# A change to a kernel

A Trainium2 kernel in raw Bass. Each change is traced through the code before it is run; then its result is given, and at the end why.

## The inputs

From the reference program:

~~~python
kernel_name = 'mk_xattn_ffn_d1_seqx_r4_f09b31'
~~~

The reference program's inputs, by name, type and shape:

~~~text
x: float32 [32, 128, 1024]
ctx_4096: float32 [32, 128, 1024]
L0_ffn_A: float32 [64, 16, 1024]
L0_ffn_B: float32 [64, 1024, 16]
L0_ffn_Wr: float32 [64, 1024]
~~~

## The kernel

This version passes the check below. Parts that the changes do not touch are left out, as marked.

~~~python
import concourse.bass as bass
from concourse import mybir
from contextlib import ExitStack
import numpy as np
L = 128
D = 1024
ROWS = 32
CH = 512
NT = CH // L
HALF = L // 2
TOPK = int(2 * np.log(L))
assert TOPK == 9
EXPERTS, RANK, CHOSEN = 64, 16, 16
KR_ALL = EXPERTS * RANK
SCALING = 32.0 / RANK
NC = D // L
AWC = KR_ALL + EXPERTS
GROUPS = ((0, 512), (512, 800), (800, AWC))
LN_EPS = 1e-5
TAKEN = -3.0e38
PLAIN = ("ident", "corr_inv")
SPLIT = ("even_fwd", "even_fwd_v", "odd_fwd", "odd_fwd_v", "even_inv", "odd_inv")
def constant_matrices():
# ... lines 24 to 42 stand in the diff
    odd_inv[HALF:] *= -1
    return dict(ident=np.eye(L), corr_inv=inv, even_fwd=even, even_fwd_v=even_v, odd_fwd=odd,
                odd_fwd_v=odd_v, even_inv=even_inv, odd_inv=odd_inv)
def high_part(a):
    f, e = np.frexp(a)
    return np.ldexp(np.rint(np.ldexp(f, 12)), e - 12)
def constant_arrays():
    m = constant_matrices()
    plain = np.concatenate([m[n] for n in PLAIN], 1).astype(np.float32)
    parts = []
# ... lines 53 to 59 stand in the diff
    fp32r = mybir.dt.float32r
    ALU = mybir.AluOpType
    ACT = mybir.ActivationFunctionType
    stack = ExitStack()
    with stack:
        def sb(name, shape, dt=fp32):
            return stack.enter_context(nc.sbuf_tensor(name, shape, dt))
        def sem(name):
            return stack.enter_context(nc.semaphore(name))
        aw = [sb(f"aw_{p}", [L, NC, AWC], fp32r) for p in ("hi", "lo")]
        bt = [sb(f"bt_{p}", [L, NC, D], fp32r) for p in ("hi", "lo")]
        plain = sb("plain", [L, len(PLAIN), L])
        split = sb("split", [L, 2 * len(SPLIT), L], fp32r)
        sign = sb("sign", [L, 1])
        ident = plain[:, 0, :]
        corr_inv = plain[:, 1, :]
# ... lines 76 to 82 stand in the diff
        qf = sb("qf", [L, CH])
        qs = sb("qs", [L, CH])
        ke_r = sb("ke_r", [L, 2, CH])
        ke_i = sb("ke_i", [L, 2, CH])
        ko_r = sb("ko_r", [L, CH])
        ko_i = sb("ko_i", [L, CH])
# ... lines 89 to 101 stand in the diff
        neg_max = sb("neg_max", [L, NT])
        next8 = sb("next8", [L, NT, 8])
        ninth = sb("ninth", [L, NT, 8])
        w_sum = sb("w_sum", [L, NT])
        w_inv = sb("w_inv", [L, NT])
        stats = sb("stats", [L, 2, 2, 6])
        mv = sb("mv", [L, 2, 2])
        rstd = sb("rstd", [L, 2])
        shift = sb("shift", [L, 2])
        minus_half = sb("minus_half", [L, 1])
        g8a = sb("g8a", [L, 8])
        g8b = sb("g8b", [L, 8])
        g_neg = sb("g_neg", [L, 1])
        g_rest = sb("g_rest", [L, EXPERTS])
        g_mark = sb("g_mark", [L, EXPERTS])
        g_exp = sb("g_exp", [L, EXPERTS])
        gate = sb("gate", [L, EXPERTS])
        g_sum = sb("g_sum", [L, 1])
        g_inv = sb("g_inv", [L, 1])
        out_scale = sb("out_scale", [L, 1])
        bank = [stack.enter_context(nc.psum_tensor(f"bank{b}", [L, 512], fp32)) for b in range(8)]
# ... lines 123 to 133 stand in the diff
        jobs += [(wr_t.rearrange("(c p) e -> p c e", p=L), aw[0][:, :, KR_ALL:], aw[1][:, :, KR_ALL:])]
        for src, dst in ((a_t, aw), (b_t, bt)):
            jobs += [(src[c * L:(c + 1) * L, n:n + CH], dst[0][:, c, n:n + CH], dst[1][:, c, n:n + CH])
                     for c in range(NC) for n in (0, CH)]
        PER_SLOT = -(-(len(jobs) - CONSTANTS) // 4)
        def staged(n):
            v = stage[n % 4]
            return v.rearrange("p (c e) -> p c e", e=EXPERTS) if n == CONSTANTS else v
        def jobs_of(i, s):
            first = CONSTANTS + (2 * i + s) * PER_SLOT
# ... lines 144 to 167 stand in the diff
            sem(n) for n in ("wt_mm", "q_mm", "ke_mm", "t_mm", "we_mm", "wo_mm", "corr_mm", "ko_mm", "out_mm",
                             "h_mm", "y_mm"))
        def after(eng, s, n):
            if not (isinstance(n, int) and n <= 0):
                eng.wait_ge(s, n)
        def alone(eng, s, n):
            if isinstance(n, int):
                eng.wait_ge(s, n)
                return
            with eng.register() as count:
                eng.reg_mov(count, n)
                n = eng.snap(count, min_val=1)
                eng.wait_ge(const_in, 32)
                eng.wait_ge(s, n)
        def iterations(eng, body):
            def peeled(i):
                body(i // 2, i % 2, i < ROWS, 1 <= i <= ROWS, i >= 2, i + 1 < ROWS)
            for i in (0, 1):
                peeled(i)
            with eng.Fori(1, ROWS // 2 - 1) as m:
                body(m, 0, True, True, True, True)
                body(m, 1, True, True, True, True)
            for i in range(ROWS - 2, ROWS + 2):
                peeled(i)
        block = stack.enter_context(nc.Block())
        @block.sync
        def _(sp):
            sp.dma_start(plain[:, :, :], plain_c.rearrange("p (n l) -> p n l", l=L)).then_inc(const_in, 16)
            sp.dma_start(sign[:, :], sign_c).then_inc(const_in, 16)
            def stage_in(n):
                if n >= 4:
# ... lines 199 to 210 stand in the diff
            load_c(0, 1)
# ... lines 212 to 262 stand in the diff
                nc.tensor.matmul(dst, st[0], mv_[0], start=start, stop=False)
                nc.tensor.matmul(dst, st[0], mv_[1], start=False, stop=False)
                return nc.tensor.matmul(dst, st[1], mv_[0], start=False, stop=stop)
            def pair(t):
                return t[0][:, :], t[1][:, :]
            def transposes():
                for h in range(2):
                    for c in range(NC // 2):
                        last = nc.tensor.transpose(P_T[h][:, c * L:(c + 1) * L],
                                                   act_in[:, (4 * h + c) * L:(4 * h + c + 1) * L], ident)
                    last.then_inc(t_mm, 1)
            def h_group(g, j):
                lo, hi = GROUPS[g]
                for c in range(NC):
                    if g == 2 and c % 4 == 0:
                        pe.wait_ge(t_hi, 4 * j + c // 4 + 1)
                        pe.wait_ge(t_lo, 4 * j + c // 4 + 1)
                    last = three(P_H[g][:, 0:hi - lo], (t_op[0][:, c, :], t_op[1][:, c, :]),
                                 (aw[0][:, c, lo:hi], aw[1][:, c, lo:hi]), c == 0, c == NC - 1)
                last.then_inc(h_mm, 1)
            def y_half(h, j):
                for c in range(NC):
                    if h == 0 and c % 4 == 0:
                        pe.wait_ge(t_hi, 4 * j + c // 4 + 3)
                        pe.wait_ge(t_lo, 4 * j + c // 4 + 3)
                    last = three(P_Y[h][:, :], (t_op[0][:, c, :], t_op[1][:, c, :]),
                                 (bt[0][:, c, h * 512:(h + 1) * 512], bt[1][:, c, h * 512:(h + 1) * 512]),
                                 c == 0, c == NC - 1)
# ... lines 291 to 296 stand in the diff
                if isinstance(m, int) and i == 2:
                    pe.wait_ge(hi_staged, len(jobs))
                    pe.wait_ge(lo_staged, len(jobs) - CONSTANTS)
# ... lines 300 to 345 stand in the diff
                        last.then_inc(corr_mm, 1)
                        if not ffn:
# ... lines 348 to 364 stand in the diff
            def copy(dst, src):
                return nc.scalar.activation(dst, src, ACT.Copy)
            def norm(dst, src, n):
                return nc.scalar.activation(dst, src, ACT.Identity, bias=shift[:, n:n + 1], scale=rstd[:, n:n + 1])
            def split_c_hi(u, s, i):
# ... lines 370 to 388 stand in the diff
                for s in range(2):
# ... lines 390 to 395 stand in the diff
                            if h == 0:
                                if s == 0:
                                    after(act, y_mm, 2 * j)
                                else:
# ... lines 400 to 465 stand in the diff
                pool.wait_ge(c_hi, u + 1)
                tt(c_op[1][:, :], c32[:, s, :], c_op[0][:, :].bitcast(fp32), ALU.subtract).then_inc(c_lo, 1)
            def split_q_lo(u):
                pool.wait_ge(q_hi, u + 1)
                tt(q_op[1][:, :], qf[:, :], q_op[0][:, :].bitcast(fp32), ALU.subtract).then_inc(q_lo, 1)
            def scale_and_shift(n, row, ready, rooted, done):
                alone(pool, ready, row + 1)
                nc.gpsimd.tensor_scalar(rstd[:, n:n + 1], mv[:, n, 1:2], LN_EPS, 1.0, ALU.add, ALU.mult)\
                    .then_inc(rooted, 1)
                pool.wait_ge(rooted, 2 * row + 1)
                tt(rstd[:, n:n + 1], rstd[:, n:n + 1], minus_half[:, :], ALU.pow).then_inc(rooted, 1)
                alone(pool, rooted, 2 * row + 2)
                nc.gpsimd.tensor_scalar(shift[:, n:n + 1], mv[:, n, 0:1], -1.0, rstd[:, n:n + 1],
                                        ALU.mult, ALU.mult).then_inc(done, 1)
            scale_and_shift(0, 0, mv1, rstd1, ln1)
            split_c_lo(0, 0)
            split_q_lo(0)
            def body(m, k, att, back, ffn, more):
                i = 2 * m + k
                j = i - 2
                for s in range(2):
                    u = 2 * i + s
# ... lines 488 to 515 stand in the diff
                            .then_inc(w_ready, 1)
            iterations(pool, body)
        @block.vector
        def _(dve):
            tt = nc.vector.tensor_tensor
            stt = nc.vector.scalar_tensor_tensor
            def statistics(src, n, row, step, done):
                for h in range(2):
                    last = nc.vector.bn_stats(stats[:, n, h, :], src[:, h * 512:(h + 1) * 512])
                last.then_inc(step, 1)
                alone(dve, step, row + 1)
                nc.vector.bn_aggr(mv[:, n, :], stats[:, n, :, :]).then_inc(done, 1)
            def choose_delays(u, corr_):
                alone(dve, corr_mm, u + 1)
                for t in range(NT):
                    last = nc.vector.max(top8[:, t, :], corr_[:, t * L:(t + 1) * L])
                last.then_inc(top_step, 1)
                dve.wait_ge(top_step, 5 * u + 1)
                nc.vector.tensor_scalar(neg_max[:, :], top8[:, :, 0], -1.0, None, ALU.mult)
                for t in range(NT):
                    last = nc.vector.match_replace(rest[:, t, :], top8[:, t, :], corr_[:, t * L:(t + 1) * L], TAKEN)
                last.then_inc(marked8, 1)
                alone(dve, marked8, u + 1)
                for t in range(NT):
                    last = nc.vector.max(next8[:, t, :], rest[:, t, :])
                last.then_inc(top_step, 1)
# ... lines 542 to 544 left out
                for t in range(NT):
                    last = nc.vector.match_replace(rest[:, t, :], ninth[:, t, :], rest[:, t, :], TAKEN)
                last.then_inc(top_step, 1)
                dve.wait_ge(top_step, 5 * u + 4)
                dve.wait_ge(w_exp, u + 1)
                for t in range(NT):
                    last = stt(w[:, t, :], rest[:, t, :], TAKEN, w[:, t, :], ALU.is_equal, ALU.mult,
                               accum_out=w_sum[:, t:t + 1])
                last.then_inc(top_step, 1)
                dve.wait_ge(top_step, 5 * u + 5)
                nc.vector.reciprocal(w_inv[:, :], w_sum[:, :]).then_inc(w_summed, 1)
            def gate_h(g, j):
                lo, hi = GROUPS[g][0] // RANK, min(GROUPS[g][1], KR_ALL) // RANK
                dve.wait_ge(h_mm, 3 * j + 3 - g)
                tt(act_in[:, lo * RANK:hi * RANK].rearrange("p (e r) -> p e r", r=RANK),
                   P_H[g][:, 0:(hi - lo) * RANK].rearrange("p (e r) -> p e r", r=RANK),
                   gate[:, lo:hi].unsqueeze(2).broadcast_to([L, hi - lo, RANK]), ALU.mult).then_inc(gated, 1)
            def gates(j):
# ... lines 563 to 565 left out
                nc.vector.max(g8a[:, :], score).then_inc(gate_step, 1)
                dve.wait_ge(gate_step, 6 * j + 1)
                nc.vector.tensor_scalar(g_neg[:, :], g8a[:, 0:1], -1.0, None, ALU.mult)
                nc.vector.match_replace(g_rest[:, :], g8a[:, :], score, TAKEN).then_inc(gates_marked, 1)
                alone(dve, gates_marked, j + 1)
                nc.vector.max(g8b[:, :], g_rest[:, :]).then_inc(gate_step, 1)
                alone(dve, gate_step, 6 * j + 2)
                nc.vector.match_replace(g_mark[:, :], g8b[:, :], g_rest[:, :], TAKEN).then_inc(gate_step, 1)
                dve.wait_ge(gate_step, 6 * j + 3)
                dve.wait_ge(gate_exp, j + 1)
                stt(gate[:, :], g_mark[:, :], TAKEN, g_exp[:, :], ALU.is_equal, ALU.mult, accum_out=g_sum[:, :])\
                    .then_inc(gate_step, 1)
                dve.wait_ge(gate_step, 6 * j + 4)
# ... lines 579 to 599 stand in the diff
                            half = slice(4 * h, 4 * h + 4)
# ... lines 601 to 663 stand in the diff
    import concourse.bacc as _bacc
    from concourse import mybir as _mybir
    from concourse.bass_utils import run_bass_kernel_spmd as _run
    a = _np.asarray(L0_ffn_A)
    b = _np.asarray(L0_ffn_B)
    plain_c, split_c, sign_c = constant_arrays()
    arrays = {
        "x": _np.ascontiguousarray(x),
        "ctx": _np.ascontiguousarray(ctx_4096),
        "a_t": _np.ascontiguousarray(a.reshape(KR_ALL, D).T),
        "wr_t": _np.ascontiguousarray(_np.asarray(L0_ffn_Wr).T),
        "b_t": _np.ascontiguousarray(b.transpose(0, 2, 1).reshape(KR_ALL, D)),
        "plain_c": plain_c, "split_c": split_c, "sign_c": sign_c,
# ... lines 677 to 680 left out
    args.append(nc.dram_tensor("out", (ROWS, L, D), _mybir.dt.float32, kind="ExternalOutput").ap())
# ... lines 682 to 684 left out
~~~

## The check

Each version is built for the chip and then run in the instruction-level simulator with its race detector on. The run must end, and the outputs must be finite and agree with the reference within bounds. A version can fail by a data race, a semaphore race, a deadlock, NaN or inf, wrong values, a read of memory that it has not written, or a refusal by the build. The simulator fills memory that was never written with NaN and refuses most reads of bytes that still belong to an earlier tile. The race detector takes semaphore waits and drains, with what follows from them, as order. Queue order serves between TensorE's matmuls and transposes, except in the row-tile case below; on another engine it does not order a compute instruction's write after an earlier compute instruction's read, whatever the distance. It also counts as data races, when nothing orders them, two engines on one PSUM bank and 32-partition quadrant, reads included; two matmuls from different row tiles of one tiling mode into one bank and quadrant; and two Pool instructions in which different Q7 cores both read or both write the same 16 partitions, the cores being counted from each operand's start partition. A wait on an engine's compute instruction covers its earlier compute instructions. Most reads of SBUF or PSUM bytes last written under another tensor's name are refused, padding included.

## Change 1, to the kernel above

~~~diff
--- before.py
+++ after.py
@@ -24,19 +24,19 @@
     t = np.arange(L)
     k = np.arange(1, HALF)
     even = np.zeros((L, L))
-    even[:, 0] = 1.0
+    even[:, 0] = np.where(t % 2 == 0, 2.0, 0.0)
     even[:, 1:HALF] = np.cos(2 * np.pi * np.outer(t, k) / L)
-    even[:, HALF] = np.where(t % 2 == 0, 1.0, -1.0)
+    even[:, HALF] = np.where(t % 2 == 0, 0.0, 2.0)
     even[:, HALF + 1:] = -np.sin(2 * np.pi * np.outer(t, k) / L)
     even_v = even.copy()
-    even_v[L - 1, 0] += L
+    even_v[L - 1, [0, HALF]] += L
     theta = np.pi * (2 * np.arange(HALF) + 1) / L
     odd = np.concatenate([np.cos(np.outer(t, theta)), -np.sin(np.outer(t, theta))], 1)
     odd_v = odd.copy()
     odd_v[L - 1] -= odd.sum(0)
     inv = even.T * (2.0 / L)
-    inv[0] /= 2
-    inv[HALF] /= 2
+    inv[0] /= 8
+    inv[HALF] /= 8
     even_inv = inv / 2
     even_inv[HALF + 1:] *= -1
     odd_inv = odd.T / L
@@ -53,7 +53,7 @@
     for n in SPLIT:
         hi = high_part(m[n])
         parts += [hi, high_part(m[n] - hi)]
-    sign = np.where(np.arange(L) < HALF, 1.0, -1.0).astype(np.float32)[:, None]
+    sign = np.where(np.arange(L) <= HALF, 1.0, -1.0).astype(np.float32)[:, None]
     return plain, np.concatenate(parts, 1).astype(np.float32), sign
 def build(nc: bass.Bass, x, ctx, a_t, wr_t, b_t, plain_c, split_c, sign_c, out):
     fp32 = mybir.dt.float32
@@ -76,7 +76,7 @@
         def const(name):
             n = 2 * SPLIT.index(name)
             return split[:, n, :], split[:, n + 1, :]
-        xa = sb("xa", [L, 2, D])
+        xa = sb("xa", [L, D])
         c32 = sb("c32", [L, 2, CH])
         c_op = [sb(f"c_{p}", [L, CH], fp32r) for p in ("hi", "lo")]
         q_op = [sb(f"q_{p}", [L, CH], fp32r) for p in ("hi", "lo")]
@@ -89,13 +89,14 @@
         rest = sb("rest", [L, NT, L])
         w = sb("w", [L, NT, L])
         wt_op = [sb(f"wt_{p}", [L, CH], fp32r) for p in ("hi", "lo")]
-        ze_op = wt_op
+        ze_op = [sb(f"ze_{p}", [L, CH], fp32r) for p in ("hi", "lo")]
         zo_op = [sb(f"zo_{p}", [L, CH], fp32r) for p in ("hi", "lo")]
         we = sb("we", [L, CH])
         we_s = sb("we_s", [L, CH])
         wo = sb("wo", [L, CH])
         wo_s = sb("wo_s", [L, CH])
         res = sb("res", [L, 2, D])
+        y = sb("y", [L, D])
         act_in = sb("act_in", [L, D])
         t_op = [sb(f"t_{p}", [L, NC, L], fp32r) for p in ("hi", "lo")]
         top8 = sb("top8", [L, NT, 8])
@@ -123,11 +124,12 @@
         P_H = bank[0:3]
         P_Y = bank[0:2]
         P_T = bank[3:5]
-        P_KO = bank[3]
+        P_KO, P_WO = bank[3], bank[4]
         P_WT = P_WE = bank[5]
-        P_Q = P_WO = P_OUT = bank[6]
+        P_Q = bank[6]
+        P_OUT = (bank[0], bank[2])
         P_KE = P_CORR = bank[7]
-        stage = [act_in[:, 0:CH], act_in[:, CH:], res[:, 1, 0:CH], res[:, 1, CH:]]
+        stage = [y[:, 0:CH], y[:, CH:], res[:, 1, 0:CH], res[:, 1, CH:]]
         split_flat = split[:, :, :].rearrange("p n l -> p (n l)")
         jobs = [(split_c[:, n:n + CH], split_flat[:, n:n + CH], None) for n in range(0, 2 * len(SPLIT) * L, CH)]
         CONSTANTS = len(jobs)
@@ -144,24 +146,23 @@
             return range(first, min(first + PER_SLOT, len(jobs)))
         const_in = sem("const_in")
         staged_in = [sem(f"staged_in{n}") for n in range(4)]
-        x_in = [sem(f"x_in{p}") for p in range(2)]
+        x_in = sem("x_in")
+        res_in = [sem(f"res_in{p}") for p in range(2)]
         c_in = [sem(f"c_in{p}") for p in range(2)]
-        q_swapped, ke_doubled, ko_doubled = sem("q_swapped"), sem("ke_doubled"), sem("ko_doubled")
-        we_swapped, wo_swapped = sem("we_swapped"), sem("wo_swapped")
-        stored = [sem(f"stored{p}") for p in range(2)]
+        stored = sem("stored")
         zeroed = sem("zeroed")
         q_lo, c_lo, q_terms, e_terms, o_terms = (sem(n) for n in ("q_lo", "c_lo", "q_terms", "e_terms", "o_terms"))
-        ze_lo, zo_lo, w_ready, half_kept = (sem(n) for n in ("ze_lo", "zo_lo", "w_ready", "half_kept"))
+        ze, zo, ze_lo, zo_lo, w_ready = (sem(n) for n in ("ze", "zo", "ze_lo", "zo_lo", "w_ready"))
         ln1, ln2, rstd1, rstd2 = (sem(n) for n in ("ln1", "ln2", "rstd1", "rstd2"))
         hi_staged = sem("hi_staged")
-        q_hi, q_full, c_hi, wt_hi, q_out, ke_out, ko_out = (
-            sem(n) for n in ("q_hi", "q_full", "c_hi", "wt_hi", "q_out", "ke_out", "ko_out"))
-        t_hi, we_out, wo_out, ze_hi, zo_hi, w_exp, ln_out, gate_exp = (
-            sem(n) for n in ("t_hi", "we_out", "wo_out", "ze_hi", "zo_hi", "w_exp", "ln_out", "gate_exp"))
+        q_hi, c_hi, wt_hi, q_swapped, ke_r_out, ke_i_out, ko_out = (
+            sem(n) for n in ("q_hi", "c_hi", "wt_hi", "q_swapped", "ke_r_out", "ke_i_out", "ko_out"))
+        t_hi, we_swapped, wo_swapped, ze_hi, zo_hi, w_exp, ln_out, gate_exp = (
+            sem(n) for n in ("t_hi", "we_swapped", "wo_swapped", "ze_hi", "zo_hi", "w_exp", "ln_out", "gate_exp"))
         lo_staged = sem("lo_staged")
-        mv1, mv2, wt_lo, t_lo, zc, ze, zo, marked8, w_summed, x2 = (
-            sem(n) for n in ("mv1", "mv2", "wt_lo", "t_lo", "zc", "ze", "zo", "marked8", "w_summed", "x2"))
-        real_term, real_terms = sem("real_term"), sem("real_terms")
+        mv1, mv2, wt_lo, t_lo, zc, marked8, w_summed, x2 = (
+            sem(n) for n in ("mv1", "mv2", "wt_lo", "t_lo", "zc", "marked8", "w_summed", "x2"))
+        q_real, e_real, o_real = sem("q_real"), sem("e_real"), sem("o_real")
         gates_marked, gated, result = (sem(n) for n in ("gates_marked", "gated", "result"))
         ln1_step, ln2_step, top_step, gate_step = (sem(n) for n in ("ln1_step", "ln2_step", "top_step", "gate_step"))
         wt_mm, q_mm, ke_mm, t_mm, we_mm, wo_mm, corr_mm, ko_mm, out_mm, h_mm, y_mm = (
@@ -199,12 +200,12 @@
                     sp.wait_ge(hi_staged, n - 3)
                     after(sp, lo_staged, n - 3 - CONSTANTS)
                 sp.dma_start(staged(n), jobs[n][0]).then_inc(staged_in[n % 4], 16)
-            def load_x(row, k):
-                sp.dma_start(xa[:, k, :], x[bass.ds(row, 1), :, :].rearrange("a p d -> (a p) d")).then_inc(x_in[k], 16)
+            def row_of(t, row):
+                return t[bass.ds(row, 1), :, :].rearrange("a p d -> (a p) d")
             def load_c(row, s):
                 sp.dma_start(c32[:, s, :], ctx[bass.ds(row, 1), :, s * CH:(s + 1) * CH]
                              .rearrange("a p d -> (a p) d")).then_inc(c_in[s], 16)
-            load_x(0, 0)
+            sp.dma_start(xa[:, :], row_of(x, 0)).then_inc(x_in, 16)
             load_c(0, 0)
             for n in range(CONSTANTS):
                 stage_in(n)
@@ -212,51 +213,31 @@
             def body(m, k, att, back, ffn, more):
                 i = 2 * m + k
                 if isinstance(m, int):
-                    next_row, done_row = i + 1, i - 2
+                    next_row, last_row, done_row = i + 1, i - 1, i - 2
                 else:
-                    next_row, done_row = sp.snap(i + 1), sp.snap(i - 2)
+                    next_row, last_row, done_row = sp.snap(i + 1), sp.snap(i - 1), sp.snap(i - 2)
                 for s in range(2):
                     u = 2 * i + s
-                    v = u - 1
-                    if s == 1 and more:
-                        after(sp, x2, 2 * i)
-                        after(sp, half_kept, i)
-                        load_x(next_row, 1 - k)
-                    if att:
-                        sp.wait_ge(q_out, u + 1)
-                        after(sp, zc, u)
-                        sp.dma_start(qs[1:HALF, :], qf[HALF + 1:L, :]).then_inc(q_swapped, 16)
-                        sp.dma_start(qs[HALF + 1:L, :], qf[1:HALF, :]).then_inc(q_swapped, 16)
-                        sp.wait_ge(ke_out, u + 1)
-                        sp.dma_start(ke_r[HALF + 1:L, s, :], ke_r[1:HALF, s, :]).then_inc(ke_doubled, 16)
-                        sp.dma_start(ke_i[1:HALF, s, :], ke_i[HALF + 1:L, s, :]).then_inc(ke_doubled, 16)
-                    if (back if s == 0 else att):
-                        after(sp, ze, v)
-                        sp.wait_ge(we_out, v + 1)
-                        sp.dma_start(we_s[1:HALF, :], we[HALF + 1:L, :]).then_inc(we_swapped, 16)
-                        sp.dma_start(we_s[HALF + 1:L, :], we[1:HALF, :]).then_inc(we_swapped, 16)
-                        sp.wait_ge(wo_out, v + 1)
-                        after(sp, zo, v)
-                        sp.dma_start(wo_s[0:HALF, :], wo[HALF:L, :]).then_inc(wo_swapped, 16)
-                        sp.dma_start(wo_s[HALF:L, :], wo[0:HALF, :]).then_inc(wo_swapped, 16)
-                    if att and more:
-                        sp.wait_ge(c_hi, u + 1)
+                    if s == 0 and back:
+                        if isinstance(m, int) and i == 2:
+                            sp.wait_ge(hi_staged, len(jobs))
+                            sp.wait_ge(lo_staged, len(jobs) - CONSTANTS)
+                        after(sp, result, 2 * i - 4)
+                        sp.dma_start(res[:, 1 - k, :], row_of(x, last_row)).then_inc(res_in[1 - k], 16)
+                    if more:
                         sp.wait_ge(c_lo, u + 1)
                         load_c(next_row, s)
-                    if att:
-                        sp.wait_ge(ko_out, u + 1)
-                        sp.dma_start(ko_r[HALF:L, :], ko_r[0:HALF, :]).then_inc(ko_doubled, 16)
-                        sp.dma_start(ko_i[0:HALF, :], ko_i[HALF:L, :]).then_inc(ko_doubled, 16)
+                    if s == 0 and more:
+                        sp.wait_ge(q_hi, 2 * i + 2)
+                        sp.dma_start(xa[:, :], row_of(x, next_row)).then_inc(x_in, 16)
                     if isinstance(m, int) and i < 2:
                         for n in jobs_of(i, s):
                             stage_in(n)
                     if s == 1 and ffn:
                         sp.wait_ge(result, 2 * (i - 1))
-                        sp.dma_start(out[bass.ds(done_row, 1), :, :].rearrange("a p d -> (a p) d"),
-                                     res[:, k, :]).then_inc(stored[k], 16)
+                        sp.dma_start(row_of(out, done_row), y[:, :]).then_inc(stored, 16)
             iterations(sp, body)
-            for k in range(2):
-                sp.wait_ge(stored[k], 16 * (ROWS // 2))
+            sp.wait_ge(stored, 16 * ROWS)
         @block.tensor
         def _(pe):
             def three(dst, st, mv_, start, stop):
@@ -291,6 +272,18 @@
                 last.then_inc(y_mm, 1)
             pe.wait_ge(const_in, 32)
             pe.wait_ge(hi_staged, CONSTANTS)
+            def start_unit(u):
+                pe.wait_ge(c_hi, u + 1)
+                pe.wait_ge(c_lo, u + 1)
+                after(pe, marked8, u)
+                after(pe, w_exp, u)
+                three(P_KE[:, :], const("even_fwd_v"), pair(c_op), True, True).then_inc(ke_mm, 1)
+                pe.wait_ge(q_hi, u + 1)
+                pe.wait_ge(q_lo, u + 1)
+                after(pe, q_real, u)
+                after(pe, q_swapped, u)
+                three(P_Q[:, :], const("even_fwd"), pair(q_op), True, True).then_inc(q_mm, 1)
+            start_unit(0)
             def body(m, k, att, back, ffn, more):
                 i = 2 * m + k
                 j = i - 2
@@ -300,46 +293,57 @@
                 for s in range(2):
                     u = 2 * i + s
                     v = u - 1
+                    z = u - 2
                     prev = back if s == 0 else att
+                    if prev:
+                        pe.wait_ge(w_ready, v + 1)
+                        after(pe, e_real, v)
+                        after(pe, we_swapped, v)
+                        for t in range(NT):
+                            last = nc.tensor.transpose(P_WT[:, t * L:(t + 1) * L], w[:, t, :], ident)
+                        last.then_inc(wt_mm, 1)
                     if ffn:
                         if s == 0:
                             pe.wait_ge(ln_out, j + 1)
                         else:
                             pe.wait_ge(gated, 3 * (j + 1))
                         after(pe, ko_out, u if att else 2 * ROWS)
+                        after(pe, o_real, v if prev else 2 * ROWS)
+                        after(pe, wo_swapped, v if prev else 2 * ROWS)
                         transposes()
-                    if prev:
-                        pe.wait_ge(w_ready, v + 1)
-                        after(pe, we_out, v)
-                        for t in range(NT):
-                            last = nc.tensor.transpose(P_WT[:, t * L:(t + 1) * L], w[:, t, :], ident)
-                        last.then_inc(wt_mm, 1)
-                    if att:
-                        pe.wait_ge(q_hi, u + 1)
-                        pe.wait_ge(q_lo, u + 1)
-                        after(pe, x2, v)
-                        three(P_Q[:, :], const("even_fwd"), pair(q_op), True, True).then_inc(q_mm, 1)
-                        pe.wait_ge(c_hi, u + 1)
-                        pe.wait_ge(c_lo, u + 1)
-                        three(P_KE[:, :], const("even_fwd_v"), pair(c_op), True, True).then_inc(ke_mm, 1)
+                    if back:
+                        pe.wait_ge(ze_hi, z + 1)
+                        pe.wait_ge(ze_lo, z + 1)
+                        pe.wait_ge(zo_hi, z + 1)
+                        pe.wait_ge(zo_lo, z + 1)
+                        if s == 0:
+                            after(pe, result, 2 * j)
+                        if s == 1 and not ffn:
+                            after(pe, x2, z - 1)
+                        three(P_OUT[s][:, :], const("even_inv"), pair(ze_op), True, False)
+                        three(P_OUT[s][:, :], const("odd_inv"), pair(zo_op), False, True).then_inc(out_mm, 1)
                     if prev:
                         pe.wait_ge(wt_hi, v + 1)
                         pe.wait_ge(wt_lo, v + 1)
                         three(P_WE[:, :], const("even_fwd"), pair(wt_op), True, True).then_inc(we_mm, 1)
-                        if att:
-                            pe.wait_ge(q_out, u + 1)
+                        if ffn:
+                            pe.wait_ge(t_hi, 4 * j + 2 * s + 2)
+                            pe.wait_ge(t_lo, 4 * j + 2 * s + 2)
                         else:
-                            pe.wait_ge(x2, v)
+                            after(pe, o_real, v)
+                            after(pe, wo_swapped, v)
                         three(P_WO[:, :], const("odd_fwd"), pair(wt_op), True, True).then_inc(wo_mm, 1)
                     if ffn and s == 0:
                         after(pe, result, 2 * j)
+                        pe.wait_ge(x2, 2 * i - 2 if back else 2 * ROWS)
                         h_group(2, j)
                         h_group(1, j)
                     if ffn and s == 1:
                         y_half(0, j)
                     if att:
                         pe.wait_ge(zc, u + 1)
-                        pe.wait_ge(ke_out, u + 1)
+                        pe.wait_ge(ke_r_out, u + 1)
+                        pe.wait_ge(ke_i_out, u + 1)
                         for t in range(NT):
                             last = nc.tensor.matmul(P_CORR[:, t * L:(t + 1) * L], qf[:, t * L:(t + 1) * L], corr_inv,
                                                     start=True, stop=True)
@@ -348,17 +352,12 @@
                             after(pe, ko_out, u)
                         three(P_KO[:, :], const("odd_fwd_v"), pair(c_op), True, True).then_inc(ko_mm, 1)
                     if ffn and s == 0:
+                        pe.wait_ge(x2, 2 * i - 1 if back else 2 * ROWS)
                         h_group(0, j)
                     if ffn and s == 1:
                         y_half(1, j)
-                    if prev:
-                        pe.wait_ge(ze_hi, v + 1)
-                        pe.wait_ge(ze_lo, v + 1)
-                        pe.wait_ge(zo_hi, v + 1)
-                        pe.wait_ge(zo_lo, v + 1)
-                        pe.wait_ge(wo_out, v + 1)
-                        three(P_OUT[:, :], const("even_inv"), pair(ze_op), True, False)
-                        three(P_OUT[:, :], const("odd_inv"), pair(zo_op), False, True).then_inc(out_mm, 1)
+                    if att and (s == 0 or more):
+                        start_unit(u + 1)
             iterations(pe, body)
         @block.scalar
         def _(act):
@@ -370,19 +369,22 @@
                 act.wait_ge(c_in[s], 16 * (i + 1))
                 after(act, ko_mm, u)
                 copy(c_op[0][:, :], c32[:, s, :]).then_inc(c_hi, 1)
-            def split_q_hi(u, s, i, k):
+            def split_q_hi(u, s, i):
                 act.wait_ge(ln1, i + 1)
                 after(act, corr_mm, u)
-                xs = xa[:, k, s * CH:(s + 1) * CH]
-                norm(qf[:, :], xs, 0).then_inc(q_full, 1)
+                xs = xa[:, s * CH:(s + 1) * CH]
+                norm(qf[:, :], xs, 0)
                 norm(q_op[0][:, :], xs, 0).then_inc(q_hi, 1)
+            def swapped(dst, src):
+                copy(dst[0:HALF, :], src[HALF:L, :])
+                return copy(dst[HALF:L, :], src[0:HALF, :])
             def stage_hi(n):
                 act.wait_ge(staged_in[n % 4], 16 * (n // 4 + 1))
                 copy(jobs[n][1], staged(n)).then_inc(hi_staged, 1)
             for n in range(CONSTANTS):
                 stage_hi(n)
             split_c_hi(0, 0, 0)
-            split_q_hi(0, 0, 0, 0)
+            split_q_hi(0, 0, 0)
             def body(m, k, att, back, ffn, more):
                 i = 2 * m + k
                 j = i - 2
@@ -390,6 +392,15 @@
                     u = 2 * i + s
                     v = u - 1
                     prev = back if s == 0 else att
+                    if att:
+                        act.wait_ge(ke_mm, u + 1)
+                        after(act, e_real, u - 1)
+                        copy(ke_r[0:HALF, s, :], P_KE[0:HALF, :])
+                        copy(ke_r[HALF:L, s, :], P_KE[0:HALF, :]).then_inc(ke_r_out, 1)
+                    if prev:
+                        act.wait_ge(wt_mm, v + 1)
+                        after(act, wo_mm, v)
+                        copy(wt_op[0][:, :], P_WT[:, :]).then_inc(wt_hi, 1)
                     if ffn:
                         for h in range(2):
                             act.wait_ge(t_mm, 4 * j + 2 * s + h + 1)
@@ -400,66 +411,61 @@
                                     act.wait_ge(h_mm, 3 * (j + 1))
                             copy(t_op[0][:, 4 * h:4 * h + 4, :].rearrange("p c l -> p (c l)"), P_T[h][:, :])\
                                 .then_inc(t_hi, 1)
-                    if prev:
-                        act.wait_ge(wt_mm, v + 1)
-                        after(act, out_mm, v)
-                        copy(wt_op[0][:, :], P_WT[:, :]).then_inc(wt_hi, 1)
                     if att:
                         act.wait_ge(q_mm, u + 1)
-                        copy(qf[:, :], P_Q[:, :]).then_inc(q_out, 1)
-                        act.wait_ge(ke_mm, u + 1)
-                        after(act, ze, u - 1)
-                        copy(ke_r[:, s, :], P_KE[:, :])
-                        copy(ke_i[HALF:L, s, :], P_KE[HALF:L, :]).then_inc(ke_out, 1)
+                        after(act, zc, u)
+                        swapped(qs, P_Q).then_inc(q_swapped, 1)
+                        after(act, e_terms, u - 1)
+                        copy(ke_i[0:HALF, s, :], P_KE[HALF:L, :])
+                        nc.scalar.activation(ke_i[HALF:L, s, :], P_KE[HALF:L, :], ACT.Copy, scale=sign[HALF:L, :])\
+                            .then_inc(ke_i_out, 1)
                     if prev:
                         act.wait_ge(we_mm, v + 1)
-                        after(act, ze_lo, v)
-                        copy(we[:, :], P_WE[:, :]).then_inc(we_out, 1)
+                        after(act, ze, v)
+                        swapped(we_s, P_WE).then_inc(we_swapped, 1)
                         act.wait_ge(wo_mm, v + 1)
-                        after(act, zo_lo, v)
-                        copy(wo[:, :], P_WO[:, :]).then_inc(wo_out, 1)
-                    if s == 0 and back:
-                        act.wait_ge(x2, 2 * i - 1)
-                        after(act, stored[1 - k], 16 * (m + k - 1))
-                        copy(res[:, 1 - k, 0:CH], xa[:, 1 - k, 0:CH]).then_inc(half_kept, 1)
+                        after(act, zo, v)
+                        swapped(wo_s, P_WO).then_inc(wo_swapped, 1)
                     if ffn and s == 0:
                         act.wait_ge(gates_marked, j + 1)
                         nc.scalar.activation(g_exp[:, :], P_H[2][:, GROUPS[2][1] - GROUPS[2][0] - EXPERTS:
                                                                  GROUPS[2][1] - GROUPS[2][0]],
                                              ACT.Exp, bias=g_neg[:, :]).then_inc(gate_exp, 1)
+                    if s == 1 and back:
+                        act.wait_ge(ln2, i)
+                        after(act, t_mm, 4 * (j + 1))
+                        norm(act_in[:, :], res[:, 1 - k, :], 1).then_inc(ln_out, 1)
                     if prev:
                         act.wait_ge(ze, v + 1)
+                        after(act, out_mm, v)
                         copy(ze_op[0][:, :], we[:, :]).then_inc(ze_hi, 1)
                         act.wait_ge(zo, v + 1)
                         copy(zo_op[0][:, :], wo[:, :]).then_inc(zo_hi, 1)
+                    if att and (s == 0 or more):
+                        split_q_hi(u + 1, 1 - s, i + s)
                     if att:
                         act.wait_ge(marked8, u + 1)
                         for t in range(NT):
                             last = nc.scalar.activation(w[:, t, :], P_CORR[:, t * L:(t + 1) * L], ACT.Exp,
                                                         bias=neg_max[:, t:t + 1])
                         last.then_inc(w_exp, 1)
-                        act.wait_ge(ko_mm, u + 1)
-                        after(act, zo, u)
-                        copy(ko_r[:, :], P_KO[:, :])
-                        copy(ko_i[HALF:L, :], P_KO[HALF:L, :]).then_inc(ko_out, 1)
                     if att and (s == 0 or more):
                         split_c_hi(u + 1, 1 - s, i + s)
-                        split_q_hi(u + 1, 1 - s, i + s, k if s == 0 else 1 - k)
+                    if att:
+                        act.wait_ge(ko_mm, u + 1)
+                        after(act, o_real, u)
+                        after(act, o_terms, u)
+                        copy(ko_r[0:HALF, :], P_KO[0:HALF, :])
+                        copy(ko_r[HALF:L, :], P_KO[0:HALF, :])
+                        copy(ko_i[0:HALF, :], P_KO[HALF:L, :])
+                        nc.scalar.mul(ko_i[HALF:L, :], P_KO[HALF:L, :], -1.0).then_inc(ko_out, 1)
                     if isinstance(m, int) and i < 2:
                         for n in jobs_of(i, s):
                             stage_hi(n)
-                    if s == 1 and back:
-                        if isinstance(m, int) and i == 1:
-                            act.wait_ge(lo_staged, len(jobs) - CONSTANTS)
-                        act.wait_ge(ln2, i)
-                        after(act, t_mm, 4 * (j + 1))
-                        norm(act_in[:, :], res[:, 1 - k, :], 1).then_inc(ln_out, 1)
             iterations(act, body)
         @block.gpsimd
         def _(pool):
             tt = nc.gpsimd.tensor_tensor
-            for t in (qs[:, :], we_s[:, :], ke_i[:, :, :]):
-                nc.gpsimd.memset(t, 0.0)
             nc.gpsimd.memset(minus_half[:, :], -0.5)
             nc.gpsimd.memset(ninth[:, :, :], TAKEN).then_inc(zeroed, 1)
             def split_c_lo(u, s):
@@ -488,28 +494,35 @@
                     v = u - 1
                     prev = back if s == 0 else att
                     if att:
-                        pool.wait_ge(q_swapped, 32 * (u + 1))
-                        pool.wait_ge(ke_doubled, 32 * (u + 1))
+                        pool.wait_ge(q_swapped, u + 1)
+                        pool.wait_ge(ke_i_out, u + 1)
                         tt(qs[:, :], qs[:, :], ke_i[:, s, :], ALU.mult).then_inc(q_terms, 1)
                     if prev:
-                        pool.wait_ge(we_swapped, 32 * (v + 1))
+                        pool.wait_ge(we_swapped, v + 1)
                         tt(we_s[:, :], we_s[:, :], ke_i[:, 1 - s, :], ALU.mult).then_inc(e_terms, 1)
-                        pool.wait_ge(wo_swapped, 32 * (v + 1))
-                        pool.wait_ge(ko_doubled, 32 * (v + 1))
+                        pool.wait_ge(wo_swapped, v + 1)
+                        pool.wait_ge(ko_out, v + 1)
                         tt(wo_s[:, :], wo_s[:, :], ko_i[:, :], ALU.mult).then_inc(o_terms, 1)
+                    if s == 1 and back:
+                        after(pool, ln_out, i - 1)
+                        scale_and_shift(1, i - 1, mv2, rstd2, ln2)
+                    if prev:
+                        pool.wait_ge(e_real, v + 1)
+                        pool.wait_ge(e_terms, v + 1)
+                        tt(we[:, :], we[:, :], we_s[:, :], ALU.add).then_inc(ze, 1)
+                        pool.wait_ge(o_real, v + 1)
+                        pool.wait_ge(o_terms, v + 1)
+                        tt(wo[:, :], wo[:, :], wo_s[:, :], ALU.add).then_inc(zo, 1)
                         pool.wait_ge(ze_hi, v + 1)
                         tt(ze_op[1][:, :], we[:, :], ze_op[0][:, :].bitcast(fp32), ALU.subtract).then_inc(ze_lo, 1)
                         pool.wait_ge(zo_hi, v + 1)
                         tt(zo_op[1][:, :], wo[:, :], zo_op[0][:, :].bitcast(fp32), ALU.subtract).then_inc(zo_lo, 1)
-                    if s == 1 and back:
-                        after(pool, ln_out, i - 1)
-                        scale_and_shift(1, i - 1, mv2, rstd2, ln2)
                     if s == 1 and more:
                         pool.wait_ge(q_hi, 2 * i + 2)
                         scale_and_shift(0, i + 1, mv1, rstd1, ln1)
                     if att and (s == 0 or more):
+                        split_q_lo(u + 1)
                         split_c_lo(u + 1, 1 - s)
-                        split_q_lo(u + 1)
                     if att:
                         pool.wait_ge(w_summed, u + 1)
                         tt(w[:, :, :], w[:, :, :], w_inv[:, :, None].broadcast_to([L, NT, L]), ALU.mult)\
@@ -579,21 +592,32 @@
                 nc.vector.reciprocal(g_inv[:, :], g_sum[:, :]).then_inc(gate_step, 1)
                 dve.wait_ge(gate_step, 6 * j + 5)
                 nc.vector.tensor_scalar(out_scale[:, :], g_inv[:, :], SCALING, None, ALU.mult).then_inc(gate_step, 1)
+            def add_up(h, j, k):
+                dve.wait_ge(y_mm, 2 * j + h + 1)
+                if h == 0:
+                    dve.wait_ge(gate_step, 6 * j + 6)
+                    after(dve, stored, 16 * j)
+                half = slice(h * 512, (h + 1) * 512)
+                stt(y[:, half], P_Y[h][:, :], out_scale[:, :], res[:, k, half], ALU.mult, ALU.add).then_inc(result, 1)
             def stage_lo(n):
                 _, hi, lo = jobs[n]
                 dve.wait_ge(hi_staged, n + 1)
                 tt(lo, staged(n), hi.bitcast(fp32), ALU.subtract).then_inc(lo_staged, 1)
             dve.wait_ge(const_in, 32)
             dve.wait_ge(zeroed, 1)
-            dve.wait_ge(x_in[0], 16)
-            statistics(xa[:, 0, :], 0, 0, ln1_step, mv1)
+            dve.wait_ge(x_in, 16)
+            statistics(xa, 0, 0, ln1_step, mv1)
             def body(m, k, att, back, ffn, more):
                 i = 2 * m + k
                 j = i - 2
                 for s in range(2):
                     u = 2 * i + s
                     v = u - 1
+                    z = u - 2
                     prev = back if s == 0 else att
+                    if prev:
+                        dve.wait_ge(wt_hi, v + 1)
+                        tt(wt_op[1][:, :], P_WT[:, :], wt_op[0][:, :].bitcast(fp32), ALU.subtract).then_inc(wt_lo, 1)
                     if ffn:
                         for h in range(2):
                             dve.wait_ge(t_hi, 4 * j + 2 * s + h + 1)
@@ -601,63 +625,50 @@
                             tt(t_op[1][:, half, :].rearrange("p c l -> p (c l)"), P_T[h][:, :],
                                t_op[0][:, half, :].rearrange("p c l -> p (c l)").bitcast(fp32), ALU.subtract)\
                                 .then_inc(t_lo, 1)
-                    if prev:
-                        dve.wait_ge(wt_hi, v + 1)
-                        tt(wt_op[1][:, :], P_WT[:, :], wt_op[0][:, :].bitcast(fp32), ALU.subtract).then_inc(wt_lo, 1)
+                    if att:
+                        dve.wait_ge(ke_r_out, u + 1)
+                        dve.wait_ge(q_swapped, u + 1)
+                        tt(qf[:, :], P_Q[:, :], ke_r[:, s, :], ALU.mult).then_inc(q_real, 1)
+                    if prev:
+                        after(dve, ze_lo, v)
+                        dve.wait_ge(we_swapped, v + 1)
+                        tt(we[:, :], P_WE[:, :], ke_r[:, 1 - s, :], ALU.mult).then_inc(e_real, 1)
+                        after(dve, zo_lo, v)
+                        dve.wait_ge(wo_swapped, v + 1)
+                        dve.wait_ge(ko_out, v + 1)
+                        tt(wo[:, :], P_WO[:, :], ko_r[:, :], ALU.mult).then_inc(o_real, 1)
+                    if back:
+                        dve.wait_ge(out_mm, z + 1)
+                        dve.wait_ge(res_in[1 - k], 16 * (m + k))
+                        half = res[:, 1 - k, s * CH:(s + 1) * CH]
+                        tt(half, half, P_OUT[s][:, :], ALU.add).then_inc(x2, 1)
+                    if att:
+                        dve.wait_ge(q_real, u + 1)
+                        dve.wait_ge(q_terms, u + 1)
+                        tt(qf[:, :], qf[:, :], qs[:, :], ALU.add).then_inc(zc, 1)
                     if s == 1 and back:
                         dve.wait_ge(x2, 2 * i)
-                        dve.wait_ge(half_kept, i)
                         after(dve, ln2, i - 1)
                         statistics(res[:, 1 - k, :], 1, i - 1, ln2_step, mv2)
-                    if att:
-                        dve.wait_ge(q_swapped, 32 * (u + 1))
-                        dve.wait_ge(ke_doubled, 32 * (u + 1))
-                        tt(qf[:, :], qf[:, :], ke_r[:, s, :], ALU.mult).then_inc(real_term, 1)
-                        dve.wait_ge(real_term, u + 1)
-                        dve.wait_ge(q_terms, u + 1)
-                        stt(qf[:, :], qs[:, :], sign[:, :], qf[:, :], ALU.mult, ALU.add).then_inc(zc, 1)
-                    if prev:
-                        dve.wait_ge(we_swapped, 32 * (v + 1))
-                        tt(we[:, :], we[:, :], ke_r[:, 1 - s, :], ALU.mult)
-                        dve.wait_ge(wo_swapped, 32 * (v + 1))
-                        dve.wait_ge(ko_doubled, 32 * (v + 1))
-                        tt(wo[:, :], wo[:, :], ko_r[:, :], ALU.mult).then_inc(real_terms, 1)
                     if ffn and s == 0:
                         gates(j)
                         gate_h(2, j)
                     if s == 1 and more:
-                        dve.wait_ge(x_in[1 - k], 16 * (m + k + 1))
+                        dve.wait_ge(x_in, 16 * (i + 2))
                         dve.wait_ge(ln1, i + 1)
-                        statistics(xa[:, 1 - k, :], 0, i + 1, ln1_step, mv1)
-                    if prev:
-                        dve.wait_ge(real_terms, v + 1)
-                        dve.wait_ge(e_terms, v + 1)
-                        stt(we[:, :], we_s[:, :], sign[:, :], we[:, :], ALU.mult, ALU.add).then_inc(ze, 1)
-                        dve.wait_ge(o_terms, v + 1)
-                        stt(wo[:, :], wo_s[:, :], sign[:, :], wo[:, :], ALU.mult, ALU.add).then_inc(zo, 1)
+                        statistics(xa, 0, i + 1, ln1_step, mv1)
+                    if ffn and s == 1:
+                        add_up(0, j, k)
                     if att:
                         choose_delays(u, P_CORR)
                     if ffn and s == 0:
                         gate_h(1, j)
                         gate_h(0, j)
                     if ffn and s == 1:
-                        for h in range(2):
-                            dve.wait_ge(y_mm, 2 * j + h + 1)
-                            if h == 0:
-                                dve.wait_ge(gate_step, 6 * j + 6)
-                            half = res[:, k, h * 512:(h + 1) * 512]
-                            stt(half, P_Y[h][:, :], out_scale[:, :], half, ALU.mult, ALU.add).then_inc(result, 1)
+                        add_up(1, j, k)
                     if isinstance(m, int) and i < 2:
                         for n in jobs_of(i, s):
                             stage_lo(n)
-                    if prev:
-                        dve.wait_ge(out_mm, v + 1)
-                        if s == 1:
-                            half = xa[:, k, 0:CH]
-                            tt(half, half, P_OUT[:, :], ALU.add).then_inc(x2, 1)
-                        else:
-                            after(dve, stored[1 - k], 16 * (m + k - 1))
-                            tt(res[:, 1 - k, CH:], xa[:, 1 - k, CH:], P_OUT[:, :], ALU.add).then_inc(x2, 1)
             iterations(dve, body)
 def kernel(x, ctx_4096, L0_ffn_A, L0_ffn_B, L0_ffn_Wr):
     import numpy as _np
~~~

### Trace

1. Diff, hunk by hunk.
- Constants: `even` columns 0 and HALF, `even_v`, `inv[0]`, `inv[HALF]`; `sign` is +1 at row 64.
- Buffers: `xa` loses a slot; `ze_op` and `y` are new; staging uses `y` in place of `act_in`.
- Banks: P_WO to 4, P_Q alone on 6, P_OUT on 0 and 2.
- Semaphores: `x_in` and `stored` become single; `res_in`, `q_real`, `e_real`, `o_real`, `ke_r_out`, `ke_i_out` are new; the `*_swapped` ones count by 1.
- SP: swap DMAs removed; residual row loaded into `res`; output stored from `y`.
- PE: `start_unit`, reordering, P_OUT one unit later (z = u-2).
- ACT: `swapped` copies, mirrored `ke_*` and `ko_*`.
- Pool: memsets removed; now adds `ze` and `zo`.
- DVE: products read PSUM; `add_up` writes `y`.

2. Do the constants still give the same transform? Rows 0 and 64 become 2E and 2O, the even- and odd-time sums. `ke_r` holds 2Ek in both rows, and `ke_i` holds 2Ok in both because sign[64] = +1. Row 0 gives 4(EqEk+OqOk) and row 64 gives 4(OqEk+EqOk). An even output needs 2E'/L, so the factor is 1/(2L). `even.T * (2.0 / L)` is 4/L there, and `/= 8` gives 1/(2L). The L repeated edge values add L/2 to each of E and O, hence L to both columns. In the correlation this is still one constant for all delays. Rows 65 and up give qi·kr − qr·ki, as before. The algebra holds.

3. SBUF bytes per partition.
- aw 69632, bt 65536, plain 1024, split 6144: 142336.
- xa 4096, c32 4096, c_op 4096, q_op 4096, qf+qs 4096: 162816.
- ke 8192, ko 4096, rest 2048, w 2048: 179200.
- wt, ze, zo 12288; we and wo with their swaps 8192: 199680.
- res 8192, y 4096, act_in 4096, t_op 8192: 224256.
- The small ones are 1672, or 1952 if padded to 32 bytes.

The total is at most 226208 against 229376 active bytes. The earlier kernel already needed about 222 KB, above the 208 KiB that remains after a descriptor carveout, so that carveout evidently does not bind here. It fits by at most about 3 KB.

4. Operands. DVE products and `x2` each take one PSUM input, within the Trainium skill's PSUM limit for VectorE. Pool operands are all SBUF. ACT copies move 64 partitions between starts 0 and 64. `scale=sign[HALF:L, :]` is a [64,1] pointer on a Copy, which the ScalarE page allows as a per-partition scale. `sign` reaches ACT by `ke_mm`, which follows `pe.wait_ge(const_in, 32)`. Are rows unwritten now that the memsets are gone? Both halves of `qs`, `we_s`, `ke_i`, `ko_i` are written before their increments, so no.

5. Bank 5. P_WT for v waits `e_real, v` and `we_swapped, v`, the two readers of the last P_WE. P_WE waits `wt_hi` and `wt_lo`. DVE waits `we_swapped` before reading P_WE, so ACT and DVE do not meet. Bank 6: `q_swapped` precedes the DVE read, and `start_unit(u+1)` waits `q_real` and `q_swapped` at u+1. Bank 7: `corr` waits both ke semaphores; the next P_KE waits `marked8` and `w_exp`.

6. Banks 3 and 4. Transposes wait `ko_out, u`, `o_real, v`, `wo_swapped, v`. P_WO in bank 4 then waits `t_hi`/`t_lo` at 4j+2s+2. P_KO in bank 3 follows h_group(2) or y_half(0), which waited for the same counts. Without ffn, P_WO waits `o_real, v` directly. At i=32, s=1 the substitutes are 2*ROWS = 64, the totals.

7. Banks 0 and 2. `x2` counts z+1.
- i=1: first use of both.
- i=2, s=0: `after(pe, result, 0)` is nothing; does the write of bank 0 race with x2 number 1? PE waits `ze_hi` 3, which follows `e_real` 3, a DVE instruction of i=1, s=1, later than that read. Ordered.
- i=10, s=0: result 16 covers P_Y[0] of row 7. h_group(2) waits x2 18, the last reader of bank 2; h_group(0) waits x2 19, the current reader of bank 0.
- i=10, s=1: bank 2 was P_H[2]; `gated` 27 covers DVE and, by `gate_exp`, ACT.
- i=33: x2 64, the total.

Accumulation into one P_OUT is two adjacent groups, start then continue, with no other start in the bank.

8. Operand buffers. ACT writes `ze_op` for v after `out_mm, v`, which is unit z, issued early in the same PE body. `ke_r` slot s held unit u-2, whose last reader is `e_real` number u-1; `ke_i` likewise by `e_terms`. `ko` for u waits `o_real, u` and `o_terms, u`, covering unit u-1. `we` is rewritten after `ze_lo, v`, itself after `ze_hi`. `qs` is rewritten after `zc, u`. DVE overwrites `qf` after `q_swapped`, which follows `q_mm` and thus `q_lo`, Pool's read. Pool's own read of `we_s` waits `e_terms`.

9. Loads. Row i+1 enters `xa` after `q_hi` 2i+2, the last norm of row i. Statistics of row i precede it through `ln1`. DVE waits 16(i+2), the exact load count. `res_in[1-k]` at i=1 is 16, at i=2 is 16 on the other one, at i=3 is 32, at i=32 is 256 (16 odd rows). The load waits result 2i-4, so row i-3 has left the slot. At i=2 it first waits for all staging, because slot 1 was a stage.

10. `y` as stage: its first result write is at i=2, s=1, after `y_mm`, and PE waited for all of `hi_staged` and `lo_staged` at i=2. Later writes wait `stored` 16j, so only one store is in flight and `stored` 512 at the end is exact. `act_in` is no longer staged, so the dropped ACT wait has no object. `out_scale` is rewritten only after h_mm of the next row, which follows `result`.

11. Deadlock trial, middle body. PE w transposes need only body u-1. ACT ke_r, wt_hi, t_hi, then qs and ke_i; Pool q_terms; DVE q_real, e_real, o_real, x2 and zc follow from WE and WO. PE corr comes after h_group(2) and (1), which beyond the waits PE has already passed need only x2 2i-2. ACT g_exp waits for gates, which follow zc. At s=1, `ln2` comes from DVE statistics after zc, then ACT norm, then ze_hi. `split_q_hi(u+1)` at s=1 needs `ln1` i+2, from the x load SP issued at s=0. c_hi waits ko_mm, issued before `start_unit(u+1)`. SP's wait on result at s=1 precedes only the store and next body's loads. No cycle.

12. First and last. Unit 0 is started ahead and unit u+1 only for `att and (s == 0 or more)`, so 64 units. At i=32, s=0 unit 63 is correlated with values; at s=1 z=63 waits ze_hi 64, made at s=0. `x2` reaches 64.

13. No fault was found. The riskiest new access is P_OUT[0] overwriting bank 0; it closes by `after(pe, result, 2 * j)` and, at i=2, by `ze_hi` through `e_real`. What remains is the tight SBUF total, the Copy with a pointer scale, and rounding that now differs between even and odd delays. The forecast is that it passes.

Verdict before the run: it passes the check (chance of passing: 83 in 100).

### Result

The version failed with a data race.

~~~text
RaceCondition: Single-core race (core 0)
WRITE(res) without proper synchronization with prior op WRITE(res) that updates staged_in2 to 144, but this WRITE only waited on staged_in2 >= 128. Both are SDMA packets (numbered per (queue, engine) ring, over the whole run, in the order their producers registered them): prior is packets on HWDGE queue of SP (qSPDynamicHW) engines 0,1,2,3,4,5,6,7,8,9,10,11,12,13,14,15 (#46 on engine 0); current is packets on HWDGE queue of SP (qSPDynamicHW) engines 0,1,2,3,4,5,6,7,8,9,10,11,12,13,14,15 (#48 on engine 0): same ring (engine 0), but no packet from #46 up to (not including) #48 carries DMB or WB, [cut]
Prior Instruction I-163 :  SP DMACopy wait:S[lo_staged]>=28 out=[dt.float32@res_set+1024:[[2048, 128], [1, 512]]] in=[dt.float32@b_t_set+917504:[[1024, 128], [1, 512]]] queue=qSPDynamicHW mode=Copy oob_is_err=True cce_op=AluOpType.bypass single_packet=False ant_dge_precooked=True  update:S[staged_in2]+=16
Current Instruction I-185 :  SP DMACopy out=[dt.float32@res_set+1024:[[2048, 128], [1, 1024]], R64[SP_bcreg0_lo:SP_bcreg0_hi]] in=[dt.float32@x_set:R[SP_tmp_183][[1024, 128], [1, 1024]], R64[SP_bcreg0_lo:SP_bcreg0_hi]] queue=qSPDynamicHW mode=Copy oob_is_err=True cce_op=AluOpType.bypass single_packet=False ant_dge_precooked=True  update:S[res_in1]+=16
~~~

## Trying a fix

The prior write stages job 34: 34 - 3 - 3 gives its lo_staged >= 28, and it is the ninth DMA on staged_in2, hence 144. The current write, which adds to res_in1, is the residual load into res slot 1 at i = 2, and had waited only for staged_in2 >= 128. Change 1 added that load behind `if isinstance(m, int) and i == 2:`. But `iterations` peels 0, 1 and 32 onwards; row 2 is the first pass of `Fori`, where m is a register, as R[SP_tmp_183] shows, so both waits are missing. A repair can make SP wait for all staging before the loop. The end of unit i = 1, s = 1 serves: every job is issued by then, whereas waiting earlier would deadlock. PE has the same dead guard, so its waits move likewise.

~~~diff
--- before.py
+++ after.py
@@ -220,7 +220,4 @@
                     u = 2 * i + s
                     if s == 0 and back:
-                        if isinstance(m, int) and i == 2:
-                            sp.wait_ge(hi_staged, len(jobs))
-                            sp.wait_ge(lo_staged, len(jobs) - CONSTANTS)
                         after(sp, result, 2 * i - 4)
                         sp.dma_start(res[:, 1 - k, :], row_of(x, last_row)).then_inc(res_in[1 - k], 16)
@@ -234,4 +231,7 @@
                         for n in jobs_of(i, s):
                             stage_in(n)
+                        if i == 1 and s == 1:
+                            sp.wait_ge(hi_staged, len(jobs))
+                            sp.wait_ge(lo_staged, len(jobs) - CONSTANTS)
                     if s == 1 and ffn:
                         sp.wait_ge(result, 2 * (i - 1))
@@ -288,7 +288,4 @@
                 i = 2 * m + k
                 j = i - 2
-                if isinstance(m, int) and i == 2:
-                    pe.wait_ge(hi_staged, len(jobs))
-                    pe.wait_ge(lo_staged, len(jobs) - CONSTANTS)
                 for s in range(2):
                     u = 2 * i + s
@@ -359,4 +356,7 @@
                     if att and (s == 0 or more):
                         start_unit(u + 1)
+                    if isinstance(m, int) and i == 1 and s == 1:
+                        pe.wait_ge(hi_staged, len(jobs))
+                        pe.wait_ge(lo_staged, len(jobs) - CONSTANTS)
             iterations(pe, body)
         @block.scalar
~~~

hi_staged 36 and lo_staged 33 cover ACT's wait for staged_in2 144 and the last reads of both res stages, so the load follows them. The new waits close no cycle: by then SP has issued row 2's loads and PE has started unit 4, all that ACT and DVE need to finish staging. No space is added. The run stopped at row 2, so later races, and altered rounding in the delay choice, remain possible; the recount found none of the former. Chance of passing: 80 in 100.

The patched version passed the check.

The run confirms that the SP waits, now emitted at i = 1, close the race; the patched version was not run on a chip. The patch cures the fault and keeps the change. PE's moved waits were not tested alone: `wt_hi`, `wt_lo`, `t_hi` and `t_lo` at i = 2 already order its reads of the staged operands, so the moved waits are not needed for this race. "peels 0, 1 and 32 onwards" is false: `range(ROWS - 2, ROWS + 2)` starts at 30.

## Why change 1 failed

A build-time guard emits a wait only on a trip where it is true, and no peeled call has i = 2. Before the change, ACT and DVE first filled slot 1 of `res`, after ACT's live `lo_staged` wait and DVE's own staging. A chip could be harmed: the Trainium skill's DMA page says one queue does not order two writes. The new row may also replace staged weights before ACT or DVE reads them, an outcome not run.

The trace in hindsight. Step 9 went wrong: "At i=2 it first waits for all staging, because slot 1 was a stage." It took the guard's condition as true without evaluating `isinstance(m, int)` against the calls in `iterations`.

Step 10 repeated the error for PE: its guard is equally dead and stood already in the kernel before the change. Its conclusion about `y` survives for another reason: the `t_hi` and `t_lo` that PE awaits at i = 2 come from ACT and DVE after their last `stage_hi` and `stage_lo`, and `y_mm` follows.

Moving the first fill of slot 1 to SP, which runs ahead, removed its protection. Step 10 dismissed the dropped ACT wait by considering `act_in` only, although the same wait also stood before ACT's copy into slot 1 of `res` at i = 2. The patched version puts the order back on SP itself.

To carry over. Where a wait sits under a build-time condition such as `isinstance(m, int) and i == 2`, list which trips are peeled and confirm that the condition is ever true. Do this especially when a buffer's first write moves to a DMA queue that runs ahead of the buffer's earlier readers.
